# A change to a kernel

A Trainium2 kernel in raw Bass. Each change is traced through the code before it is run; then its result is given, and at the end why.

## The inputs

From the reference program:

~~~python
kernel_name = 'mk_xattn_seq_d4_seqx_r8_e28e34'
~~~

The reference program's inputs, by name, type and shape:

~~~text
x: float32 [128, 64, 128]
ctx_1024: float32 [128, 64, 128]
L0_xattn_Wq: float32 [128, 128]
L0_xattn_bq: float32 [128]
L0_xattn_Wk: float32 [128, 128]
L0_xattn_bk: float32 [128]
L0_xattn_Wv: float32 [128, 128]
L0_xattn_bv: float32 [128]
L0_xattn_Wo: float32 [128, 128]
L0_xattn_bo: float32 [128]
L0_xattn_ln1_g: float32 [128]
L0_xattn_ln1_b: float32 [128]
L0_xattn_W1: float32 [128, 512]
L0_xattn_b1: float32 [512]
L0_xattn_W2: float32 [512, 128]
L0_xattn_b2: float32 [128]
L0_xattn_ln2_g: float32 [128]
L0_xattn_ln2_b: float32 [128]
L1_xattn_Wq: float32 [128, 128]
L1_xattn_bq: float32 [128]
L1_xattn_Wk: float32 [128, 128]
L1_xattn_bk: float32 [128]
L1_xattn_Wv: float32 [128, 128]
L1_xattn_bv: float32 [128]
L1_xattn_Wo: float32 [128, 128]
L1_xattn_bo: float32 [128]
L1_xattn_W1: float32 [128, 512]
L1_xattn_b1: float32 [512]
L1_xattn_W2: float32 [512, 128]
L1_xattn_b2: float32 [128]
L2_xattn_Wt: float32 [128, 128]
L2_xattn_bt: float32 [128]
L2_xattn_Wv: float32 [128, 128]
L2_xattn_bv: float32 [128]
L2_xattn_Wg: float32 [128, 256]
L2_xattn_bg: float32 [128]
L2_xattn_gamma: float32 [128]
L2_xattn_beta: float32 [128]
L3_xattn_wq: float32 [128, 1024]
L3_xattn_wk: float32 [128, 1024]
L3_xattn_wv: float32 [128, 1024]
L3_xattn_wo: float32 [1024, 128]
L3_xattn_norm_w: float32 [128]
~~~

## The kernel

This version passes the check below. Parts that the changes do not touch are left out, as marked.

~~~python
from contextlib import ExitStack
import concourse.bass as bass
from concourse import mybir
F32 = mybir.dt.float32
BF16 = mybir.dt.bfloat16
ALU = mybir.AluOpType
ACT = mybir.ActivationFunctionType
AX = mybir.AxisListType
P = 128
B, L = 128, 64
GB = 8
TOK = GB * L
CH = TOK // P
G = B // GB
FT = 4
PAIRS = 8
LN_EPS = 1e-5
RMS_EPS = 1e-6
SCALE8 = 8.0 ** -0.5
NBANK = 8
NSLOT = 4
NSLOT_T = 2
DEPTH = 4
VEC = {n: i for i, n in enumerate(
    ["bq0", "bk0", "bv0", "bo0", "ln1_g", "ln1_b", "b2_0", "ln2_g", "ln2_b",
     "bq1", "bk1", "bv1", "bo1", "b2_1", "bt", "bvis", "bg", "norm_w"]
    + [f"b1_{l}_{j}" for l in range(2) for j in range(FT)])}
SQ = ["Wq0", "Wk0", "Wv0", "Wo0", "Wq1", "Wk1", "Wv1", "Wo1", "WtT", "WvisT", "WgtT", "WgvT"]
WCOL = {n: i * P for i, n in enumerate(SQ)}
_at = len(SQ) * P
for _n, _w in [("W1_0", 512), ("W2_0", 512), ("W1_1", 512), ("W2_1", 512),
               ("wq3", 1024), ("wk3", 1024), ("wv3", 1024), ("wo3", 1024)]:
    WCOL[_n] = _at
    _at += _w
WCOLS = _at
CCOL = {"ident": 0, "causal": 128, "m_sa": 192, "m_c": 196, "m_a": 200, "m_v": 202}
CCOLS = 202 + 128
def order(phase):
    chain = [("load",)]
    for l in range(2):
        chain += [("qk", l), ("v", l)] + [("pool",), ("vis",), ("gv",)] * (1 - l) +  [("att", l, s) for s in range(GB + DEPTH)] + [("attout", l)]
        if l == 0:
            chain += [("lnT", 0), ("lnZ", 0), ("lnF", 0)]
        chain += [("ffn", l)]
        if l == 0:
            chain += [("lnT", 1), ("lnZ", 1), ("lnF", 1)]
    chain += [("tp",), ("agree",), ("gate", 0), ("gate", 1), ("gate", 2),
              ("lnT", 2), ("lnZ", 2), ("lnY",), ("lnF", 2)]
    last = GB + DEPTH - 1
    finish = [("q3", p) for p in range(PAIRS)] + [("att3", s) for s in range(GB + DEPTH)] \
        + [("out3", k) for k in range(CH)]
    finish_after = {("load",): 3, ("qk", 0): 3, ("v", 0): 2,
                    ("att", 0, last - 2): 1, ("att", 0, last - 1): 1, ("att", 0, last): 1,
                    ("attout", 0): 1, ("lnT", 0): 2, ("lnZ", 0): 1, ("lnF", 0): 1, ("ffn", 0): 1,
                    ("lnT", 1): 2, ("lnZ", 1): 1, ("lnF", 1): 1, ("qk", 1): 1,
                    ("att", 1, last - 2): 1, ("att", 1, last - 1): 1}
    kv = [("k3", p) for p in range(PAIRS)] + [("v3", b) for b in range(GB)]
    kv_after = {("att", 1, last): 1, ("attout", 1): 1, ("ffn", 1): 1, ("tp",): 1, ("agree",): 2,
                ("gate", 0): 2, ("gate", 1): 2, ("gate", 2): 1, ("lnT", 2): 2, ("lnZ", 2): 2, ("lnY",): 1}
    if phase == "last":
        return finish
    weave(chain, kv, kv_after)
    if phase == "body":
        weave(chain, finish, finish_after)
    return chain
def weave(steps, fillers, after):
    assert sum(after.values()) == len(fillers)
    fillers = list(fillers)
    for step, n in after.items():
        i = steps.index(step) + 1
        steps[i:i] = fillers[:n]
        del fillers[:n]
def tiles_of(step):
    kind = step[0]
# ... lines 75 to 86 left out
    if kind in ("lnT", "lnF"):
# ... lines 88 to 98 left out
    if kind in ("gate", "lnZ", "lnY", "pool"):
# ... lines 100 to 102 left out
    if kind in ("k3", "v3", "q3"):
# ... lines 104 to 109 left out
def read_by(tile):
    kind, rest = (tile, ()) if isinstance(tile, str) else (tile[0], tile[1:])
    if kind in ("S", "PT"):
        return {"S": "exp_ready", "PT": "probT_ready"}[kind], GB * rest[0] + rest[1] + 1
    if kind in ("q", "k"):
        return {"q": "qm_ready", "k": "km_ready"}[kind], rest[0] + 1
    if kind in ("v", "O"):
        return {"v": "vm_ready", "O": "ctx_half"}[kind], 2 * rest[0] + rest[1] + 1
    if kind in ("o", "f"):
# ... lines 119 to 125 left out
    if kind in ("k3", "v3", "q3", "S3", "PT3", "O3"):
        name = {"S3": "exp3_ready", "PT3": "prob3T_ready", "O3": "ctx3_ready"}.get(kind, kind + "_ready")
        return name, rest[0] + 1
    return {"xT": "xT_ready", "cT": "cT_ready", "vis": "vis_ready", "gv": "gv_ready", "tp": "tp_ready",
            "gp": "gate_b", "ag": "centred", "y3": "out_ready"}[kind], 1
FINISH_TILES = ("q3", "S3", "PT3", "O3", "y3")
BANKS = {"chain": (0, 1, 2, 3), "fill": (4, 5, 6), "values": (7,)}
def banks_for(tile):
    if tile[0] == "O":
        return "values"
    return "fill" if tile[0] in ("k3", "v3") or is_finish(tile) else "chain"
def is_finish(tile):
    return (tile if isinstance(tile, str) else tile[0]) in FINISH_TILES
class Signal:
    def __init__(self, sem, per_group):
        self.sem, self.per_group = sem, per_group
    def __call__(self, group, n):
        return self.sem, group * self.per_group + n
class Turn:
    ON_BANK, BANK = {}, {}
    TILES = {ph: [t for s in order(ph) for t in tiles_of(s)] for ph in ("first", "body", "last")}
    def __init__(self, phase, j=0):
        self.phase, self.j = phase, j
        self.chain = {"first": 0, "body": j + 1, "last": None}[phase]
        self.finish = {"first": None, "body": j, "last": G - 1}[phase]
        self.before = {"first": lambda b: 0,
                       "body": lambda b: self.uses("first", b) + j * self.uses("body", b),
                       "last": lambda b: self.uses("first", b) + (G - 1) * self.uses("body", b)}[phase]
    def bank_in(self, phase, tile):
        banks = BANKS[banks_for(tile)]
        tiles = [t for t in self.TILES[phase] if banks_for(t) == banks_for(tile)]
        return banks[(tiles.index(tile) - len(tiles)) % len(banks)]
    def on_bank(self, phase, b):
        if (phase, b) not in self.ON_BANK:
            self.ON_BANK[phase, b] = [t for t in self.TILES[phase] if self.bank_in(phase, t) == b]
        return self.ON_BANK[phase, b]
    def fillings(self, phase, b):
        return [t for t in self.on_bank(phase, b) if t[0] != "O"]
    def uses(self, phase, b):
        return len(self.fillings(phase, b))
    def bank(self, tile):
        if (self.phase, tile) not in self.BANK:
            self.BANK[self.phase, tile] = self.bank_in(self.phase, tile)
        return self.BANK[self.phase, tile]
    def filled(self, tile):
        b = self.bank(tile)
        return self.before(b) + self.fillings(self.phase, b).index(tile) + 1
    def previous(self, tile):
        b = self.bank(tile)
        tiles = self.on_bank(self.phase, b)
        i = tiles.index(tile)
        if i:
            old = tiles[i - 1]
            return old, self.finish if is_finish(old) else self.chain
        if self.phase == "first":
            return None, None
        old = self.on_bank("body", b)[-1]
        assert not is_finish(old) and old == self.on_bank("first", b)[-1]
        return old, self.finish
def xattn_sequence_kernel(nc, x, ctx_in, weights, vectors, gamma_rows, beta_rows, constants, out):
    with ExitStack() as stack:
        def sb(name, shape, dt=F32):
            return stack.enter_context(nc.sbuf_tensor(name, shape, dt))
        def sem(name):
            return stack.enter_context(nc.semaphore(name))
        wt = sb("wt", [P, WCOLS])
        vec = sb("vec", [P, len(VEC)])
        cst = sb("cst", [P, CCOLS])
        ident_b = sb("ident_b", [P, P], BF16)
        causal_b = sb("causal_b", [P, L], BF16)
        gamma = sb("gamma", [P, P])
        beta = sb("beta", [P, P])
# ... lines 198 to 203 left out
        ident = cst[:, 0:P]
        def w(name, c0=0, n=P):
            return wt[:, WCOL[name] + c0:WCOL[name] + c0 + n]
        def v(name):
            return vec[:, VEC[name]:VEC[name] + 1]
        def c(name, k=0, n=1):
            return cst[:, CCOL[name] + k:CCOL[name] + k + n]
        x_in = sb("x_in", [P, CH, P])
        c_in = sb("c_in", [P, CH, P])
        y_out = sb("y_out", [P, CH, P])
        xT = sb("xT", [P, TOK])
        cT = sb("cT", [P, TOK])
        Qm = sb("Qm", [P, GB, 4, L])
        Km = sb("Km", [P, GB, 4, L])
        Vm = sb("Vm", [P, GB, P])
        half_ctx = sb("half_ctx", [P, 2, 4, L])
        aT = sb("aT", [P, GB, L])
        fT = sb("fT", [P, TOK])
        x1T = sb("x1T", [P, TOK])
        x2T = sb("x2T", [P, TOK])
        hT = sb("hT", [P, FT, TOK])
        stats = sb("stats", [P, CH, 6])
        stats_wait = sb("stats_wait", [P, 1])
        mv = sb("mv", [P, CH, 2])
# ... lines 228 to 230 left out
        pooled = sb("pooled", [P, GB])
        vis = sb("vis", [P, GB])
        gv = sb("gv", [P, GB])
        tpT = sb("tpT", [P, TOK])
        agree_in = sb("agree_in", [P, TOK])
        amax = sb("amax", [P, GB])
        asum = sb("asum", [P, GB])
        ainv = sb("ainv", [P, GB])
        route = sb("route", [P, TOK])
        gate = sb("gate", [P, TOK])
        y = sb("y", [P, CH, P])
        ynT = sb("ynT", [P, TOK])
        sq = sb("sq", [P, CH, P])
        msum = sb("msum", [P, CH])
        ms_eps = sb("ms_eps", [P, CH])
        rms = sb("rms", [P, CH])
        Q3 = sb("Q3", [P, PAIRS, GB, L])
        K3 = sb("K3", [P, PAIRS, GB, 2, L])
        V3 = sb("V3", [P, GB, PAIRS, 2, L])
        psum = [stack.enter_context(nc.psum_tensor(f"bank{i}", [P, 512], F32)) for i in range(NBANK)]
        bank_filled = [sem(f"bank_filled{i}") for i in range(NBANK)]
        signals = {}
        def signal(name, per_group):
            signals[name] = Signal(sem(name), per_group)
            return signals[name]
        x_loaded = signal("x_loaded", 32)
        y_out_free = signal("y_out_free", 16)
        out_ready = signal("out_ready", 1)
        xT_ready = signal("xT_ready", 1)
        cT_ready = signal("cT_ready", 1)
        qm_ready = signal("qm_ready", 2)
        km_ready = signal("km_ready", 2)
        vm_ready = signal("vm_ready", 4)
        pv_done = signal("pv_done", 16)
# ... lines 265 to 277 left out
        vis_ready = signal("vis_ready", 1)
        gv_ready = signal("gv_ready", 1)
        tp_ready = signal("tp_ready", 1)
# ... lines 281 to 295 left out
        ms_ready = signal("ms_ready", 1)
        rms_ready = signal("rms_ready", 1)
        yn_ready = signal("yn_ready", 1)
        ynT_ready = signal("ynT_ready", 1)
        k3_ready = signal("k3_ready", 8)
        v3_ready = signal("v3_ready", 8)
        q3_ready = signal("q3_ready", 8)
# ... lines 303 to 318 left out
        softmax01 = Softmax("", 2 * GB, SCALE8)
        softmax3 = Softmax("3", GB, 1.0)
        setup_loaded, setup_done = sem("setup_loaded"), sem("setup_done")
        def emptied(turn, tile):
            old, group = turn.previous(tile)
            if old is None:
                return None
            name, n = read_by(old)
            return signals[name](group, n)
        def filled(turn, tile):
            return bank_filled[turn.bank(tile)], turn.filled(tile)
        def run(eng, steps):
            for s in order("first"):
                steps(Turn("first"), s)
            with nc.Fori(0, G - 1, engines=(eng.engine,), hint_back_edge=True) as j:
                turn = Turn("body", j)
                for s in order("body"):
                    steps(turn, s)
            for s in order("last"):
                steps(Turn("last"), s)
        block = stack.enter_context(nc.Block())
        @block.sync
        def _(sp):
            sp.dma_start(wt[:, :], weights).then_inc(setup_loaded, 16)
            for dst, src in ((vec, vectors), (cst, constants), (gamma, gamma_rows)):
                sp.dma_start(dst[:, :], src).then_inc(setup_loaded, 16)
            sp.dma_start(beta[:, :], beta_rows).then_inc(y_out_free.sem, 16)
            def load(group):
                rows = x[bass.ds(group * TOK, TOK), :].rearrange("(c p) f -> p c f", p=P)
                sp.dma_start(x_in[:, :, :], rows).then_inc(x_loaded.sem, 16)
                rows = ctx_in[bass.ds(group * TOK, TOK), :].rearrange("(c p) f -> p c f", p=P)
                sp.dma_start(c_in[:, :, :], rows).then_inc(x_loaded.sem, 16)
            def store(group):
                sp.wait_ge(*out_ready(group, 1))
                rows = out[bass.ds(group * TOK, TOK), :].rearrange("(c p) f -> p c f", p=P)
                sp.dma_start(rows, y_out[:, :, :]).then_inc(y_out_free.sem, 16)
            load(0)
            sp.wait_ge(*xT_ready(0, 1))
            sp.wait_ge(*cT_ready(0, 1))
            load(1)
            with sp.Fori(0, G - 2) as j:
                store(j)
                sp.wait_ge(*xT_ready(j + 1, 1))
                sp.wait_ge(*cT_ready(j + 1, 1))
                load(j + 2)
            store(G - 2)
            store(G - 1)
            sp.wait_ge(y_out_free.sem, 16 * (G + 1))
        @block.tensor
        def _(pe):
            pe.wait_ge(setup_loaded, 16 * 4)
            pe.wait_ge(setup_done, 2)
            def fill(turn, tile, last):
                last.then_inc(bank_filled[turn.bank(tile)], 1)
            def mm(o, lhsT, rhs, start=True, stop=True):
                return nc.tensor.matmul(o, lhsT, rhs, start=start, stop=stop, skip_group_check=True)
            def linear(turn, tile, wname, src, c0=0):
                if emptied(turn, tile):
                    pe.wait_ge(*emptied(turn, tile))
                o = psum[turn.bank(tile)]
                fill(turn, tile, mm(o[:, :], w(wname, c0), src))
            def transpose4(turn, tile, src):
                if emptied(turn, tile):
                    pe.wait_ge(*emptied(turn, tile))
                o = psum[turn.bank(tile)]
                for k in range(CH):
                    last = nc.tensor.transpose(o[:, k * P:(k + 1) * P], src(k), ident)
                fill(turn, tile, last)
# ... lines 387 to 406 left out
            def steps(turn, step):
# ... lines 408 to 412 left out
                elif kind == "qk":
                    l = step[1]
                    if l == 0:
                        pe.wait_ge(*xT_ready(g, 1))
                        pe.wait_ge(*cT_ready(g, 1))
                    else:
                        pe.wait_ge(*ln_out(g, 2))
                    linear(turn, ("q", l), f"Wq{l}", xT[:, :] if l == 0 else x2T[:, :])
                    linear(turn, ("k", l), f"Wk{l}", cT[:, :])
                elif kind == "v":
                    l = step[1]
                    for hf in range(2):
                        if emptied(turn, ("v", l, hf)):
                            pe.wait_ge(*emptied(turn, ("v", l, hf)))
                        o = psum[turn.bank(("v", l, hf))]
                        for i in range(4):
# ... lines 429 to 439 left out
                        tile = ("S", l, b)
# ... lines 441 to 452 left out
                    def values(b):
                        tile = ("O", l, b // 4)
                        if b == 0:
                            pe.wait_ge(*vm_ready(g, 2 * l + 2))
                        if b % 4 == 0 and emptied(turn, tile):
                            pe.wait_ge(*emptied(turn, tile))
                        o = psum[turn.bank(tile)]
                        for t in range(4):
                            last = mm(o[32 * t:32 * t + 32, (b % 4) * P:(b % 4 + 1) * P],
                                      Vm[:, b, 32 * t:32 * t + 32], softmax01.probT[:, b % NSLOT_T, t, :])
                        last.then_inc(pv_done.sem, 1)
# ... lines 464 to 510 left out
                elif kind == "agree":
# ... lines 512 to 514 left out
                    if emptied(turn, "ag"):
                        pe.wait_ge(*emptied(turn, "ag"))
                    o = psum[turn.bank("ag")]
                    fill(turn, "ag", mm(o[:, :], ones[:, :], agree_in[:, :]))
                elif kind == "k3":
                    linear(turn, step, "wk3", cT[:, :], step[1] * P)
                elif kind == "v3":
                    b = step[1]
                    if emptied(turn, step):
                        pe.wait_ge(*emptied(turn, step))
                    o = psum[turn.bank(step)]
                    for c2 in range(2):
                        wv = w("wv3", 0, 1024).rearrange("i (p g d) -> i g p d", g=2, d=L)[:, c2]
                        last = mm(o[64 * c2:64 * c2 + 64, :], cT[:, b * L:(b + 1) * L], wv)
                    fill(turn, step, last)
                elif kind == "q3":
                    pe.wait_ge(*ynT_ready(turn.finish, 1))
                    linear(turn, step, "wq3", ynT[:, :], step[1] * P)
                elif kind == "att3":
                    g3, s = turn.finish, step[1]
                    def scores3(b):
                        if b == 0:
                            pe.wait_ge(*q3_ready(g3, PAIRS))
                            pe.wait_ge(*k3_ready(g3, PAIRS))
                            pe.wait_ge(*v3_ready(g3, GB))
                        tile = ("S3", b)
                        if emptied(turn, tile):
                            pe.wait_ge(*emptied(turn, tile))
                        o = psum[turn.bank(tile)]
                        for t in range(4):
                            for a in range(2):
                                last = mm(o[64 * a:64 * a + 64, t * P:(t + 1) * P], Q3[:, 2 * t + a, b, :],
                                          K3[:, 2 * t + a, b, :, :].rearrange("p g k -> p (g k)"), start=(t == 0))
                        fill(turn, tile, last)
# ... lines 549 to 574 left out
            run(pe, steps)
        @block.scalar
        def _(act):
            act.wait_ge(setup_loaded, 16 * 4)
            act.wait_ge(setup_done, 2)
            def steps(turn, step):
                kind, g = step[0], turn.chain
                if kind == "load":
                    act.wait_ge(*filled(turn, "xT"))
                    o = psum[turn.bank("xT")]
                    nc.scalar.activation(xT[:, :], o[:, :], ACT.Identity).then_inc(xT_ready.sem, 1)
                elif kind == "qk":
                    l = step[1]
                    tile = ("q", l)
                    act.wait_ge(*filled(turn, tile))
                    o = psum[turn.bank(tile)]
                    for k in range(4):
# ... lines 592 to 594 left out
                elif kind in ("att", "att3"):
# ... lines 596 to 598 left out
                    S_, PT_ = (("S3",), ("PT3",)) if three else (("S", step[1]), ("PT", step[1]))
# ... lines 600 to 623 left out
                elif kind == "lnF":
# ... lines 625 to 627 left out
                    if n < 2:
                        dst = (x1T, x2T)[n]
                        nc.scalar.activation(dst[:, :], o[:, :], ACT.Identity, bias=v(f"ln{n + 1}_b"),
                                             scale=v(f"ln{n + 1}_g")).then_inc(ln_out.sem, 1)
                    else:
                        nc.scalar.activation(ynT[:, :], o[:, :], ACT.Identity,
                                             scale=v("norm_w")).then_inc(ynT_ready.sem, 1)
                elif kind == "lnZ" and step[1] == 2:
                    act.wait_ge(*y_ready(g, 1))
                    for k in range(CH):
                        last = nc.scalar.activation(sq[:, k, :], y[:, k, :], ACT.Square, scale=P ** -0.5,
                                                    accum_out=msum[:, k:k + 1])
                    last.then_inc(square_done.sem, 1)
                elif kind == "ffn":
# ... lines 642 to 666 left out
                elif kind == "k3":
                    p = step[1]
                    act.wait_ge(*filled(turn, step))
                    o = psum[turn.bank(step)]
                    for c2 in range(2):
                        h = slice(64 * c2, 64 * c2 + 64)
                        last = nc.scalar.activation(K3[h, p, :, c2, :], o[h, :].rearrange("d (b k) -> d b k", b=GB),
                                                    ACT.Identity)
                    last.then_inc(k3_ready.sem, 1)
                elif kind == "v3":
                    b = step[1]
                    act.wait_ge(*filled(turn, step))
                    o = psum[turn.bank(step)]
                    for c2 in range(2):
                        h = slice(64 * c2, 64 * c2 + 64)
                        last = nc.scalar.activation(V3[h, b, :, c2, :], o[h, :].rearrange("k (p d) -> k p d", p=PAIRS),
                                                    ACT.Identity)
                    last.then_inc(v3_ready.sem, 1)
            run(act, steps)
        @block.gpsimd
        def _(pool):
            pool.memset(V3[:, :, :, :, :], 0.0)
            pool.memset(half[:, :], -0.5)
            pool.memset(ln_eps[:, :], LN_EPS)
            pool.memset(rms_eps[:, :], RMS_EPS)
            pool.memset(ones[:, :], 1.0).then_inc(setup_done, 1)
            pool.wait_ge(setup_done, 2)
            def steps(turn, step):
                kind, g = step[0], turn.chain
                if kind in ("att", "att3"):
                    three = kind == "att3"
                    s = step[-1]
                    sm, grp, n0 = (softmax3, turn.finish, 0) if three else (softmax01, g, GB * step[1])
                    if 0 <= s - 2 < GB:
                        b = s - 2
                        pool.wait_ge(*sm.rinv_ready(grp, n0 + b + 1))
                        pr = sm.prob[:, b % NSLOT]
                        ri = sm.rinv[:, b % NSLOT, :].unsqueeze(2).broadcast_to([P, 8, L])
                        nc.gpsimd.tensor_tensor(pr, pr, ri, ALU.mult).then_inc(sm.norm_ready.sem, 1)
                elif kind == "lnT":
                    n = step[1]
                    pool.wait_ge(*mv_ready(g, n + 1))
                    nc.gpsimd.tensor_tensor(var_eps[:, :], mv[:, :, 1], ln_eps[:, :], ALU.add)\
                        .then_inc(var_ready.sem, 1)
                    pool.wait_ge(*var_ready(g, n + 1))
                    nc.gpsimd.tensor_tensor(rstd[:, :], var_eps[:, :], half[:, :], ALU.pow)\
                        .then_inc(rstd_ready.sem, 1)
                elif kind == "lnY":
                    pool.wait_ge(*square_done(g, 1))
                    nc.gpsimd.tensor_tensor(ms_eps[:, :], msum[:, :], rms_eps[:, :], ALU.add)\
                        .then_inc(ms_ready.sem, 1)
                    pool.wait_ge(*ms_ready(g, 1))
                    nc.gpsimd.tensor_tensor(rms[:, :], ms_eps[:, :], half[:, :], ALU.pow)\
                        .then_inc(rms_ready.sem, 1)
            run(pool, steps)
        @block.vector
        def _(dve):
            dve.memset(K3[:, :, :, :, :], 0.0)
            dve.wait_ge(setup_loaded, 16 * 4)
            dve.tensor_copy(ident_b[:, :], ident)
            dve.tensor_copy(causal_b[:, :], c("causal", 0, L))
            for l in range(2):
                dve.tensor_scalar(bqm[:, l, :], c("m_sa", 0, 4), v(f"bq{l}"), None, ALU.mult)
            dve.tensor_scalar(bg_half[:, :], v("bg"), 0.5, None, ALU.mult).then_inc(setup_done, 1)
            dve.wait_ge(setup_done, 2)
            def seqs(ap):
                return ap.rearrange("p (b q) -> p b q", b=GB)
            def over_tokens(ap):
                return ap[:, :].unsqueeze(2).broadcast_to([P, GB, L])
            def steps(turn, step):
                kind, g = step[0], turn.chain
                if kind == "load":
                    dve.wait_ge(*filled(turn, "cT"))
                    o = psum[turn.bank("cT")]
                    nc.vector.tensor_copy(cT[:, :], o[:, :]).then_inc(cT_ready.sem, 1)
                elif kind == "qk":
                    l = step[1]
                    dve.wait_ge(*filled(turn, ("k", l)))
                    o = psum[turn.bank(("k", l))]
                    for k in range(4):
# ... lines 747 to 810 left out
                elif kind == "lnZ":
# ... lines 812 to 818 left out
                    last.then_inc(z_ready.sem, 1)
                    if n == 2:
                        dve.wait_ge(*z_ready(g, 3))
                        nc.vector.tensor_tensor(y[:, :, :], z[:, :, :],
                                                gamma[:, :].unsqueeze(1).broadcast_to([P, CH, P]), ALU.mult)\
                            .then_inc(y_a.sem, 1)
                        dve.wait_ge(*y_a(g, 1))
                        dve.wait_ge(y_out_free.sem, 16)
                        nc.vector.tensor_tensor(y[:, :, :], y[:, :, :],
                                                beta[:, :].unsqueeze(1).broadcast_to([P, CH, P]), ALU.add)\
                            .then_inc(y_ready.sem, 1)
# ... lines 830 to 832 left out
                    for k in range(CH):
                        last = nc.vector.tensor_scalar(z[:, k, :], y[:, k, :], rms[:, k:k + 1], None, ALU.mult)
                    last.then_inc(yn_ready.sem, 1)
                elif kind == "ffn":
                    l = step[1]
                    dve.wait_ge(*filled(turn, ("f", l)))
                    o = psum[turn.bank(("f", l))]
                    if l == 0:
# ... lines 841 to 896 left out
                elif kind == "out3" and step[1] == CH - 1:
                    dve.wait_ge(*filled(turn, "y3"))
                    o = psum[turn.bank("y3")]
                    dve.wait_ge(*y_out_free(turn.finish, 16))
                    nc.vector.tensor_tensor(y_out[:, :, :], o[:, :].rearrange("p (c f) -> p c f", c=CH),
                                            y[:, :, :], ALU.add).then_inc(out_ready.sem, 1)
            run(dve, steps)
def kernel(**inputs):
    import numpy as np
    import concourse.bacc as bacc
    from concourse.bass_utils import run_bass_kernel_spmd
    a = {k: np.asarray(val) for k, val in inputs.items()}
    l0, l1, l2, l3 = (lambda n: a["L0_xattn_" + n]), (lambda n: a["L1_xattn_" + n]), \
        (lambda n: a["L2_xattn_" + n]), (lambda n: a["L3_xattn_" + n])
    def rows_to_columns(m):
        n = m.shape[0] // P
        return m.reshape(n, P, m.shape[1]).transpose(1, 0, 2).reshape(P, -1)
    mats = {"Wq0": l0("Wq"), "Wk0": l0("Wk"), "Wv0": l0("Wv"), "Wo0": l0("Wo"),
            "Wq1": l1("Wq"), "Wk1": l1("Wk"), "Wv1": l1("Wv"), "Wo1": l1("Wo"),
            "WtT": l2("Wt").T, "WvisT": l2("Wv").T, "WgtT": l2("Wg")[:, :P].T, "WgvT": l2("Wg")[:, P:].T,
            "W1_0": l0("W1"), "W2_0": rows_to_columns(l0("W2")), "W1_1": l1("W1"), "W2_1": rows_to_columns(l1("W2")),
            "wq3": l3("wq"), "wk3": l3("wk"), "wv3": l3("wv"), "wo3": rows_to_columns(l3("wo"))}
    weights = np.ascontiguousarray(np.concatenate([mats[n] for n in WCOL], axis=1))
    vecs = {"bq0": l0("bq"), "bk0": l0("bk"), "bv0": l0("bv"), "bo0": l0("bo"), "ln1_g": l0("ln1_g"),
            "ln1_b": l0("ln1_b"), "b2_0": l0("b2"), "ln2_g": l0("ln2_g"), "ln2_b": l0("ln2_b"),
            "bq1": l1("bq"), "bk1": l1("bk"), "bv1": l1("bv"), "bo1": l1("bo"), "b2_1": l1("b2"),
            "bt": l2("bt"), "bvis": l2("bv"), "bg": l2("bg"), "norm_w": l3("norm_w")}
    for l, b1 in enumerate((l0("b1"), l1("b1"))):
        for j in range(FT):
            vecs[f"b1_{l}_{j}"] = b1[j * P:(j + 1) * P]
    vectors = np.ascontiguousarray(np.stack([vecs[n] for n in VEC], axis=1))
    f = np.arange(P)
    t, am, c2 = f // 32, (f // 16) % 2, (f // 8) % 2
    q, k = np.arange(P)[:, None] % L, np.arange(L)[None, :]
    constants = np.zeros((P, CCOLS), np.float32)
    constants[:, 0:P] = np.eye(P)
    constants[:, CCOL["causal"]:CCOL["causal"] + L] = np.where((k < q) | (q == 0), 0.0, -1e30)
    for i in range(4):
        constants[:, CCOL["m_sa"] + i] = (t // 2 == i // 2) & (am == i % 2)
        constants[:, CCOL["m_c"] + i] = (t % 2 == i // 2) & (c2 == i % 2)
    for i in range(2):
        constants[:, CCOL["m_a"] + i] = am == i
    constants[:, CCOL["m_v"]:CCOL["m_v"] + P] = c2[None, :] == (np.arange(P) // L)[:, None]
    arrays = {"x": np.ascontiguousarray(a["x"]).reshape(B * L, P),
              "ctx": np.ascontiguousarray(a["ctx_1024"]).reshape(B * L, P),
              "weights": weights, "vectors": vectors,
              "gamma": np.ascontiguousarray(np.broadcast_to(l2("gamma"), (P, P))),
              "beta": np.ascontiguousarray(np.broadcast_to(l2("beta"), (P, P))),
              "constants": constants}
    nc = bacc.Bacc("TRN2", target_bir_lowering=False, num_devices=1)
    args = [nc.dram_tensor("in_" + n, m.shape, mybir.dt.from_np(m.dtype), kind="ExternalInput").ap()
            for n, m in arrays.items()]
    args.append(nc.dram_tensor("out", (B * L, P), F32, kind="ExternalOutput").ap())
    xattn_sequence_kernel(nc, *args)
    r = run_bass_kernel_spmd(nc, [{"in_" + n: m for n, m in arrays.items()}], core_ids=[0])
    return r.results[0]["out"].reshape(B, L, P)
~~~

## The check

Each version is built for the chip and then run in the instruction-level simulator with its race detector on. The run must end, and the outputs must be finite and agree with the reference within bounds. A version can fail by a data race, a semaphore race, a deadlock, NaN or inf, wrong values, a read of memory that it has not written, or a refusal by the build. The simulator fills memory that was never written with NaN and refuses most reads of bytes that still belong to an earlier tile.

## Change 1, to the kernel above

~~~diff
--- before.py
+++ after.py
@@ -2,6 +2,7 @@
 import concourse.bass as bass
 from concourse import mybir
 F32 = mybir.dt.float32
+F32R = mybir.dt.float32r
 BF16 = mybir.dt.bfloat16
 ALU = mybir.AluOpType
 ACT = mybir.ActivationFunctionType
@@ -25,14 +26,15 @@
     ["bq0", "bk0", "bv0", "bo0", "ln1_g", "ln1_b", "b2_0", "ln2_g", "ln2_b",
      "bq1", "bk1", "bv1", "bo1", "b2_1", "bt", "bvis", "bg", "norm_w"]
     + [f"b1_{l}_{j}" for l in range(2) for j in range(FT)])}
-SQ = ["Wq0", "Wk0", "Wv0", "Wo0", "Wq1", "Wk1", "Wv1", "Wo1", "WtT", "WvisT", "WgtT", "WgvT"]
+SQ = ["Wq0", "Wv0", "Wo0", "Wq1", "Wv1", "Wo1", "WtT", "WvisT", "WgtT", "WgvT"]
 WCOL = {n: i * P for i, n in enumerate(SQ)}
 _at = len(SQ) * P
-for _n, _w in [("W1_0", 512), ("W2_0", 512), ("W1_1", 512), ("W2_1", 512),
-               ("wq3", 1024), ("wk3", 1024), ("wv3", 1024), ("wo3", 1024)]:
+for _n, _w in [("W1_0", 512), ("W2_0", 512), ("W1_1", 512), ("W2_1", 512), ("wo3", 1024)]:
     WCOL[_n] = _at
     _at += _w
 WCOLS = _at
+SPLIT = {"Wk0": 0, "Wk1": 128, "wk3": 256, "wv3": 1280, "wq3": 2304}
+SPLIT_COLS = 3328
 CCOL = {"ident": 0, "causal": 128, "m_sa": 192, "m_c": 196, "m_a": 200, "m_v": 202}
 CCOLS = 202 + 128
 def order(phase):
@@ -126,7 +128,7 @@
     if kind in ("k3", "v3", "q3", "S3", "PT3", "O3"):
         name = {"S3": "exp3_ready", "PT3": "prob3T_ready", "O3": "ctx3_ready"}.get(kind, kind + "_ready")
         return name, rest[0] + 1
-    return {"xT": "xT_ready", "cT": "cT_ready", "vis": "vis_ready", "gv": "gv_ready", "tp": "tp_ready",
+    return {"xT": "xT_ready", "cT": "c_low_ready", "vis": "vis_ready", "gv": "gv_ready", "tp": "tp_ready",
             "gp": "gate_b", "ag": "centred", "y3": "out_ready"}[kind], 1
 FINISH_TILES = ("q3", "S3", "PT3", "O3", "y3")
 BANKS = {"chain": (0, 1, 2, 3), "fill": (4, 5, 6), "values": (7,)}
@@ -182,13 +184,15 @@
         old = self.on_bank("body", b)[-1]
         assert not is_finish(old) and old == self.on_bank("first", b)[-1]
         return old, self.finish
-def xattn_sequence_kernel(nc, x, ctx_in, weights, vectors, gamma_rows, beta_rows, constants, out):
+def xattn_sequence_kernel(nc, x, ctx_in, weights, split_weights, vectors, gamma_rows, beta_rows, constants, out):
     with ExitStack() as stack:
         def sb(name, shape, dt=F32):
             return stack.enter_context(nc.sbuf_tensor(name, shape, dt))
         def sem(name):
             return stack.enter_context(nc.semaphore(name))
         wt = sb("wt", [P, WCOLS])
+        w_high = sb("w_high", [P, SPLIT_COLS], F32R)
+        w_low = sb("w_low", [P, SPLIT_COLS], F32R)
         vec = sb("vec", [P, len(VEC)])
         cst = sb("cst", [P, CCOLS])
         ident_b = sb("ident_b", [P, P], BF16)
@@ -204,15 +208,19 @@
         ident = cst[:, 0:P]
         def w(name, c0=0, n=P):
             return wt[:, WCOL[name] + c0:WCOL[name] + c0 + n]
+        def w_split(name, c0=0, n=P):
+            at = SPLIT[name] + c0
+            return w_high[:, at:at + n], w_low[:, at:at + n]
         def v(name):
             return vec[:, VEC[name]:VEC[name] + 1]
         def c(name, k=0, n=1):
             return cst[:, CCOL[name] + k:CCOL[name] + k + n]
         x_in = sb("x_in", [P, CH, P])
         c_in = sb("c_in", [P, CH, P])
-        y_out = sb("y_out", [P, CH, P])
         xT = sb("xT", [P, TOK])
         cT = sb("cT", [P, TOK])
+        c_high = sb("c_high", [P, TOK + L], F32R)
+        c_low = sb("c_low", [P, TOK + L], F32R)
         Qm = sb("Qm", [P, GB, 4, L])
         Km = sb("Km", [P, GB, 4, L])
         Vm = sb("Vm", [P, GB, P])
@@ -221,7 +229,7 @@
         fT = sb("fT", [P, TOK])
         x1T = sb("x1T", [P, TOK])
         x2T = sb("x2T", [P, TOK])
-        hT = sb("hT", [P, FT, TOK])
+        hT = Km[:, :, :, :].rearrange("p b c k -> p (b c k)").rearrange("p (j n) -> p j n", j=FT)
         stats = sb("stats", [P, CH, 6])
         stats_wait = sb("stats_wait", [P, 1])
         mv = sb("mv", [P, CH, 2])
@@ -231,22 +239,21 @@
         pooled = sb("pooled", [P, GB])
         vis = sb("vis", [P, GB])
         gv = sb("gv", [P, GB])
-        tpT = sb("tpT", [P, TOK])
-        agree_in = sb("agree_in", [P, TOK])
+        tpT, agree_in, route, gate = (
+            Qm[:, :, :, :].rearrange("p b a q -> p (b a q)")[:, i * TOK:(i + 1) * TOK] for i in range(4))
         amax = sb("amax", [P, GB])
         asum = sb("asum", [P, GB])
         ainv = sb("ainv", [P, GB])
-        route = sb("route", [P, TOK])
-        gate = sb("gate", [P, TOK])
         y = sb("y", [P, CH, P])
-        ynT = sb("ynT", [P, TOK])
-        sq = sb("sq", [P, CH, P])
+        yn_high = sb("yn_high", [P, TOK], F32R)
+        yn_low = sb("yn_low", [P, TOK], F32R)
         msum = sb("msum", [P, CH])
         ms_eps = sb("ms_eps", [P, CH])
         rms = sb("rms", [P, CH])
         Q3 = sb("Q3", [P, PAIRS, GB, L])
         K3 = sb("K3", [P, PAIRS, GB, 2, L])
         V3 = sb("V3", [P, GB, PAIRS, 2, L])
+        w_stage = K3[:, :, :, :, :].rearrange("p a b c k -> p (a b c k)")[:, 0:SPLIT_COLS]
         psum = [stack.enter_context(nc.psum_tensor(f"bank{i}", [P, 512], F32)) for i in range(NBANK)]
         bank_filled = [sem(f"bank_filled{i}") for i in range(NBANK)]
         signals = {}
@@ -254,10 +261,12 @@
             signals[name] = Signal(sem(name), per_group)
             return signals[name]
         x_loaded = signal("x_loaded", 32)
-        y_out_free = signal("y_out_free", 16)
+        y_free = signal("y_free", 16)
         out_ready = signal("out_ready", 1)
         xT_ready = signal("xT_ready", 1)
         cT_ready = signal("cT_ready", 1)
+        c_high_ready = signal("c_high_ready", 1)
+        c_low_ready = signal("c_low_ready", 1)
         qm_ready = signal("qm_ready", 2)
         km_ready = signal("km_ready", 2)
         vm_ready = signal("vm_ready", 4)
@@ -296,6 +305,7 @@
         ms_ready = signal("ms_ready", 1)
         rms_ready = signal("rms_ready", 1)
         yn_ready = signal("yn_ready", 1)
+        yn_high_ready = signal("yn_high_ready", 1)
         ynT_ready = signal("ynT_ready", 1)
         k3_ready = signal("k3_ready", 8)
         v3_ready = signal("v3_ready", 8)
@@ -319,6 +329,8 @@
         softmax01 = Softmax("", 2 * GB, SCALE8)
         softmax3 = Softmax("3", GB, 1.0)
         setup_loaded, setup_done = sem("setup_loaded"), sem("setup_done")
+        split_loaded, w_high_ready, w_low_ready = sem("split_loaded"), sem("w_high_ready"), sem("w_low_ready")
+        keys_cleared = sem("keys_cleared")
         def emptied(turn, tile):
             old, group = turn.previous(tile)
             if old is None:
@@ -342,7 +354,8 @@
             sp.dma_start(wt[:, :], weights).then_inc(setup_loaded, 16)
             for dst, src in ((vec, vectors), (cst, constants), (gamma, gamma_rows)):
                 sp.dma_start(dst[:, :], src).then_inc(setup_loaded, 16)
-            sp.dma_start(beta[:, :], beta_rows).then_inc(y_out_free.sem, 16)
+            sp.dma_start(w_stage, split_weights).then_inc(split_loaded, 16)
+            sp.dma_start(beta[:, :], beta_rows).then_inc(y_free.sem, 16)
             def load(group):
                 rows = x[bass.ds(group * TOK, TOK), :].rearrange("(c p) f -> p c f", p=P)
                 sp.dma_start(x_in[:, :, :], rows).then_inc(x_loaded.sem, 16)
@@ -351,19 +364,19 @@
             def store(group):
                 sp.wait_ge(*out_ready(group, 1))
                 rows = out[bass.ds(group * TOK, TOK), :].rearrange("(c p) f -> p c f", p=P)
-                sp.dma_start(rows, y_out[:, :, :]).then_inc(y_out_free.sem, 16)
+                sp.dma_start(rows, y[:, :, :]).then_inc(y_free.sem, 16)
             load(0)
             sp.wait_ge(*xT_ready(0, 1))
-            sp.wait_ge(*cT_ready(0, 1))
+            sp.wait_ge(*c_low_ready(0, 1))
             load(1)
             with sp.Fori(0, G - 2) as j:
                 store(j)
                 sp.wait_ge(*xT_ready(j + 1, 1))
-                sp.wait_ge(*cT_ready(j + 1, 1))
+                sp.wait_ge(*c_low_ready(j + 1, 1))
                 load(j + 2)
             store(G - 2)
             store(G - 1)
-            sp.wait_ge(y_out_free.sem, 16 * (G + 1))
+            sp.wait_ge(y_free.sem, 16 * (G + 1))
         @block.tensor
         def _(pe):
             pe.wait_ge(setup_loaded, 16 * 4)
@@ -377,6 +390,15 @@
                     pe.wait_ge(*emptied(turn, tile))
                 o = psum[turn.bank(tile)]
                 fill(turn, tile, mm(o[:, :], w(wname, c0), src))
+            def split_mm(o, lhsT, rhs):
+                mm(o, lhsT[0], rhs[0], stop=False)
+                mm(o, lhsT[0], rhs[1], start=False, stop=False)
+                return mm(o, lhsT[1], rhs[0], start=False)
+            def split_linear(turn, tile, wname, src, c0=0):
+                if emptied(turn, tile):
+                    pe.wait_ge(*emptied(turn, tile))
+                o = psum[turn.bank(tile)]
+                fill(turn, tile, split_mm(o[:, :], w_split(wname, c0), src))
             def transpose4(turn, tile, src):
                 if emptied(turn, tile):
                     pe.wait_ge(*emptied(turn, tile))
@@ -414,11 +436,14 @@
                     l = step[1]
                     if l == 0:
                         pe.wait_ge(*xT_ready(g, 1))
-                        pe.wait_ge(*cT_ready(g, 1))
                     else:
                         pe.wait_ge(*ln_out(g, 2))
                     linear(turn, ("q", l), f"Wq{l}", xT[:, :] if l == 0 else x2T[:, :])
-                    linear(turn, ("k", l), f"Wk{l}", cT[:, :])
+                    if l == 0:
+                        pe.wait_ge(*c_low_ready(g, 1))
+                        if turn.phase == "first":
+                            pe.wait_ge(w_low_ready, 1)
+                    split_linear(turn, ("k", l), f"Wk{l}", (c_high[:, 0:TOK], c_low[:, 0:TOK]))
                 elif kind == "v":
                     l = step[1]
                     for hf in range(2):
@@ -517,19 +542,18 @@
                     o = psum[turn.bank("ag")]
                     fill(turn, "ag", mm(o[:, :], ones[:, :], agree_in[:, :]))
                 elif kind == "k3":
-                    linear(turn, step, "wk3", cT[:, :], step[1] * P)
+                    split_linear(turn, step, "wk3", (c_high[:, 0:TOK], c_low[:, 0:TOK]), step[1] * P)
                 elif kind == "v3":
                     b = step[1]
+                    two = slice(b * L, b * L + P)
                     if emptied(turn, step):
                         pe.wait_ge(*emptied(turn, step))
                     o = psum[turn.bank(step)]
-                    for c2 in range(2):
-                        wv = w("wv3", 0, 1024).rearrange("i (p g d) -> i g p d", g=2, d=L)[:, c2]
-                        last = mm(o[64 * c2:64 * c2 + 64, :], cT[:, b * L:(b + 1) * L], wv)
-                    fill(turn, step, last)
+                    fill(turn, step, split_mm(o[:, :], (c_high[:, two], c_low[:, two]),
+                                              w_split("wv3", b % 2 * TOK, TOK)))
                 elif kind == "q3":
                     pe.wait_ge(*ynT_ready(turn.finish, 1))
-                    linear(turn, step, "wq3", ynT[:, :], step[1] * P)
+                    split_linear(turn, step, "wq3", (yn_high[:, :], yn_low[:, :]), step[1] * P)
                 elif kind == "att3":
                     g3, s = turn.finish, step[1]
                     def scores3(b):
@@ -575,6 +599,8 @@
             run(pe, steps)
         @block.scalar
         def _(act):
+            act.wait_ge(split_loaded, 16)
+            nc.scalar.activation(w_high[:, :], w_stage, ACT.Identity).then_inc(w_high_ready, 1)
             act.wait_ge(setup_loaded, 16 * 4)
             act.wait_ge(setup_done, 2)
             def steps(turn, step):
@@ -583,6 +609,11 @@
                     act.wait_ge(*filled(turn, "xT"))
                     o = psum[turn.bank("xT")]
                     nc.scalar.activation(xT[:, :], o[:, :], ACT.Identity).then_inc(xT_ready.sem, 1)
+                    act.wait_ge(*filled(turn, "cT"))
+                    o = psum[turn.bank("cT")]
+                    nc.scalar.activation(c_high[:, 0:TOK], o[:, :], ACT.Identity)
+                    nc.scalar.activation(c_high[:, TOK:TOK + L], o[:, 0:L], ACT.Identity)\
+                        .then_inc(c_high_ready.sem, 1)
                 elif kind == "qk":
                     l = step[1]
                     tile = ("q", l)
@@ -630,12 +661,12 @@
                         nc.scalar.activation(dst[:, :], o[:, :], ACT.Identity, bias=v(f"ln{n + 1}_b"),
                                              scale=v(f"ln{n + 1}_g")).then_inc(ln_out.sem, 1)
                     else:
-                        nc.scalar.activation(ynT[:, :], o[:, :], ACT.Identity,
-                                             scale=v("norm_w")).then_inc(ynT_ready.sem, 1)
+                        nc.scalar.activation(yn_high[:, :], o[:, :], ACT.Identity,
+                                             scale=v("norm_w")).then_inc(yn_high_ready.sem, 1)
                 elif kind == "lnZ" and step[1] == 2:
                     act.wait_ge(*y_ready(g, 1))
                     for k in range(CH):
-                        last = nc.scalar.activation(sq[:, k, :], y[:, k, :], ACT.Square, scale=P ** -0.5,
+                        last = nc.scalar.activation(z[:, k, :], y[:, k, :], ACT.Square, scale=P ** -0.5,
                                                     accum_out=msum[:, k:k + 1])
                     last.then_inc(square_done.sem, 1)
                 elif kind == "ffn":
@@ -667,20 +698,24 @@
                 elif kind == "k3":
                     p = step[1]
                     act.wait_ge(*filled(turn, step))
+                    if turn.phase == "first" and p == 0:
+                        act.wait_ge(keys_cleared, 1)
                     o = psum[turn.bank(step)]
                     for c2 in range(2):
                         h = slice(64 * c2, 64 * c2 + 64)
-                        last = nc.scalar.activation(K3[h, p, :, c2, :], o[h, :].rearrange("d (b k) -> d b k", b=GB),
-                                                    ACT.Identity)
+                        own = (slice(0, 4, 3), slice(1, 3))[c2]
+                        last = nc.scalar.activation(
+                            K3[h, p].rearrange("d (m e) g k -> d m (e g) k", e=2)[:, :, own, :],
+                            o[h, :].rearrange("d (m e k) -> d m e k", e=2, k=L), ACT.Identity)
                     last.then_inc(k3_ready.sem, 1)
                 elif kind == "v3":
                     b = step[1]
                     act.wait_ge(*filled(turn, step))
                     o = psum[turn.bank(step)]
-                    for c2 in range(2):
-                        h = slice(64 * c2, 64 * c2 + 64)
-                        last = nc.scalar.activation(V3[h, b, :, c2, :], o[h, :].rearrange("k (p d) -> k p d", p=PAIRS),
-                                                    ACT.Identity)
+                    for half_of in range(2):
+                        h = slice(64 * half_of, 64 * half_of + 64)
+                        last = nc.scalar.activation(V3[h, (b + half_of) % GB, :, b % 2, :],
+                                                    o[h, :].rearrange("k (p d) -> k p d", p=PAIRS), ACT.Identity)
                     last.then_inc(v3_ready.sem, 1)
             run(act, steps)
         @block.gpsimd
@@ -690,6 +725,8 @@
             pool.memset(ln_eps[:, :], LN_EPS)
             pool.memset(rms_eps[:, :], RMS_EPS)
             pool.memset(ones[:, :], 1.0).then_inc(setup_done, 1)
+            pool.wait_ge(w_low_ready, 1)
+            pool.memset(K3[:, :, :, :, :], 0.0).then_inc(keys_cleared, 1)
             pool.wait_ge(setup_done, 2)
             def steps(turn, step):
                 kind, g = step[0], turn.chain
@@ -721,13 +758,14 @@
             run(pool, steps)
         @block.vector
         def _(dve):
-            dve.memset(K3[:, :, :, :, :], 0.0)
             dve.wait_ge(setup_loaded, 16 * 4)
             dve.tensor_copy(ident_b[:, :], ident)
             dve.tensor_copy(causal_b[:, :], c("causal", 0, L))
             for l in range(2):
                 dve.tensor_scalar(bqm[:, l, :], c("m_sa", 0, 4), v(f"bq{l}"), None, ALU.mult)
             dve.tensor_scalar(bg_half[:, :], v("bg"), 0.5, None, ALU.mult).then_inc(setup_done, 1)
+            dve.wait_ge(w_high_ready, 1)
+            dve.tensor_tensor(w_low[:, :], w_stage, w_high[:, :], ALU.subtract).then_inc(w_low_ready, 1)
             dve.wait_ge(setup_done, 2)
             def seqs(ap):
                 return ap.rearrange("p (b q) -> p b q", b=GB)
@@ -739,6 +777,10 @@
                     dve.wait_ge(*filled(turn, "cT"))
                     o = psum[turn.bank("cT")]
                     nc.vector.tensor_copy(cT[:, :], o[:, :]).then_inc(cT_ready.sem, 1)
+                    dve.wait_ge(*c_high_ready(g, 1))
+                    nc.vector.tensor_tensor(c_low[:, 0:TOK], o[:, :], c_high[:, 0:TOK], ALU.subtract)
+                    nc.vector.tensor_tensor(c_low[:, TOK:TOK + L], o[:, 0:L], c_high[:, TOK:TOK + L], ALU.subtract)\
+                        .then_inc(c_low_ready.sem, 1)
                 elif kind == "qk":
                     l = step[1]
                     dve.wait_ge(*filled(turn, ("k", l)))
@@ -819,11 +861,11 @@
                     last.then_inc(z_ready.sem, 1)
                     if n == 2:
                         dve.wait_ge(*z_ready(g, 3))
+                        dve.wait_ge(*y_free(g, 16))
                         nc.vector.tensor_tensor(y[:, :, :], z[:, :, :],
                                                 gamma[:, :].unsqueeze(1).broadcast_to([P, CH, P]), ALU.mult)\
                             .then_inc(y_a.sem, 1)
                         dve.wait_ge(*y_a(g, 1))
-                        dve.wait_ge(y_out_free.sem, 16)
                         nc.vector.tensor_tensor(y[:, :, :], y[:, :, :],
                                                 beta[:, :].unsqueeze(1).broadcast_to([P, CH, P]), ALU.add)\
                             .then_inc(y_ready.sem, 1)
@@ -833,6 +875,11 @@
                     for k in range(CH):
                         last = nc.vector.tensor_scalar(z[:, k, :], y[:, k, :], rms[:, k:k + 1], None, ALU.mult)
                     last.then_inc(yn_ready.sem, 1)
+                elif kind == "lnF" and step[1] == 2:
+                    dve.wait_ge(*yn_high_ready(g, 1))
+                    o = psum[turn.bank(step)]
+                    nc.vector.scalar_tensor_tensor(yn_low[:, :], o[:, :], v("norm_w"), yn_high[:, :],
+                                                   ALU.mult, ALU.subtract).then_inc(ynT_ready.sem, 1)
                 elif kind == "ffn":
                     l = step[1]
                     dve.wait_ge(*filled(turn, ("f", l)))
@@ -897,8 +944,7 @@
                 elif kind == "out3" and step[1] == CH - 1:
                     dve.wait_ge(*filled(turn, "y3"))
                     o = psum[turn.bank("y3")]
-                    dve.wait_ge(*y_out_free(turn.finish, 16))
-                    nc.vector.tensor_tensor(y_out[:, :, :], o[:, :].rearrange("p (c f) -> p c f", c=CH),
+                    nc.vector.tensor_tensor(y[:, :, :], o[:, :].rearrange("p (c f) -> p c f", c=CH),
                                             y[:, :, :], ALU.add).then_inc(out_ready.sem, 1)
             run(dve, steps)
 def kernel(**inputs):
@@ -915,8 +961,11 @@
             "Wq1": l1("Wq"), "Wk1": l1("Wk"), "Wv1": l1("Wv"), "Wo1": l1("Wo"),
             "WtT": l2("Wt").T, "WvisT": l2("Wv").T, "WgtT": l2("Wg")[:, :P].T, "WgvT": l2("Wg")[:, P:].T,
             "W1_0": l0("W1"), "W2_0": rows_to_columns(l0("W2")), "W1_1": l1("W1"), "W2_1": rows_to_columns(l1("W2")),
-            "wq3": l3("wq"), "wk3": l3("wk"), "wv3": l3("wv"), "wo3": rows_to_columns(l3("wo"))}
+            "wq3": l3("wq"), "wk3": l3("wk"),
+            "wv3": l3("wv").reshape(P, PAIRS, 2, L).transpose(0, 2, 1, 3).reshape(P, -1),
+            "wo3": rows_to_columns(l3("wo"))}
     weights = np.ascontiguousarray(np.concatenate([mats[n] for n in WCOL], axis=1))
+    split_weights = np.ascontiguousarray(np.concatenate([mats[n] for n in SPLIT], axis=1))
     vecs = {"bq0": l0("bq"), "bk0": l0("bk"), "bv0": l0("bv"), "bo0": l0("bo"), "ln1_g": l0("ln1_g"),
             "ln1_b": l0("ln1_b"), "b2_0": l0("b2"), "ln2_g": l0("ln2_g"), "ln2_b": l0("ln2_b"),
             "bq1": l1("bq"), "bk1": l1("bk"), "bv1": l1("bv"), "bo1": l1("bo"), "b2_1": l1("b2"),
@@ -939,7 +988,7 @@
     constants[:, CCOL["m_v"]:CCOL["m_v"] + P] = c2[None, :] == (np.arange(P) // L)[:, None]
     arrays = {"x": np.ascontiguousarray(a["x"]).reshape(B * L, P),
               "ctx": np.ascontiguousarray(a["ctx_1024"]).reshape(B * L, P),
-              "weights": weights, "vectors": vectors,
+              "weights": weights, "split_weights": split_weights, "vectors": vectors,
               "gamma": np.ascontiguousarray(np.broadcast_to(l2("gamma"), (P, P))),
               "beta": np.ascontiguousarray(np.broadcast_to(l2("beta"), (P, P))),
               "constants": constants}
~~~

### Trace

1. Diff, in order.
- F32R is added. `SQ`, `WCOL` and `SPLIT` move five matrices out of `wt`.
- `read_by("cT")` becomes `c_low_ready`.
- New buffers: `w_high`, `w_low`, `c_high`, `c_low`, `yn_high`, `yn_low`.
- Removed buffers: `y_out`, `ynT`, `sq`. `hT` aliases `Km`; `tpT`, `agree_in`, `route`, `gate` alias `Qm`; `w_stage` aliases `K3`.
- Semaphores: `y_free`, `c_high_ready`, `c_low_ready`, `yn_high_ready`, `split_loaded`, `w_high_ready`, `w_low_ready`, `keys_cleared`.
- SP loads the split weights and stores from `y`.
- PE gains `split_mm`; k, k3, v3 and q3 use it.
- ACT makes the high parts, squares into `z`, and writes K3 and V3 in a new layout.
- Pool clears K3. DVE makes the low parts and adds in place into `y`.
- Host: `wv3` is permuted and `split_weights` added.

2. Space and offsets. `wt` goes from 1536+2048+4096 = 7680 columns to 1280+2048+1024 = 4352, saving 13312 bytes. The removed or aliased buffers are 2048 (`y_out`) + 8192 (`hT`) + 4·2048 + 2048 (`ynT`) + 2048 (`sq`) = 22528. Saved: 35840. Added: 2·13312 + 2·2304 + 2·2048 = 35328. The total shrinks by 512 bytes. `SPLIT` offsets 0, 128, 256, 1280, 2304 plus 1024 end at 3328, matching the concatenation order. `setup_loaded` still receives wt, vec, cst, gamma: 64.

3. Setup order. Could K3 be cleared while it is still staging? The DMA fills `w_stage`, 3328 of 8192 columns. ACT waits 16 and writes `w_high`; DVE waits `w_high_ready` and reads stage and high into `w_low`; Pool waits `w_low_ready` before `memset(K3...)`. ACT's read precedes `w_high_ready`, so it is covered too. ACT's first K3 write has `act.wait_ge(keys_cleared, 1)`. Pool and DVE both increment `setup_done` before their new waits, and ACT's first instruction needs only the DMA, so there is no cycle. PE waits `w_low_ready` at the first qk, before any split product.

4. Context split. Who orders cT's readers? DVE copies bank to `cT`; ACT writes 512+64 columns of `c_high`, then `c_high_ready`; DVE waits it and writes both pieces of `c_low`, then `c_low_ready`. The bank is released on that last signal, which covers all readers. PE lost `cT_ready` but waits `c_low_ready`, incremented by a later DVE instruction. Overwriting next group needs `filled(cT)`, issued by PE after the previous k3 and v3 matmuls; the Trainium skill's TensorE page says matmuls complete in program order.

5. Same bank, two engines. Both `dve.wait_ge(*filled(turn, "cT"))` and `act.wait_ge(*filled(turn, "cT"))` open at once, so DVE's `tensor_copy` and ACT's first activation may read one bank together. The Trainium skill's PSUM page says such reads collide on silicon, read against read included. Nothing in the printed lines orders them. No bytes are written by either side in PSUM, so it is not a conflict of values; whether the check's detector counts read with read is not settled by the code. This stays open as the main risk.

6. v3 by hand. b=0: columns 0:128, sequences 0 and 1, weights g=0. Writes V3[0:64, 0, :, 0] and V3[64:128, 1, :, 0]. b=1: g=1, V3[0:64, 1, :, 1] and V3[64:128, 2, :, 1]. b=7: columns 448:576, within 576; the last 64 are sequence 0; V3[64:128, 0, :, 1]. So even sequences have g=0 low and g=1 high, odd ones the reverse. All 16 blocks are written, and the other blocks stay zero from Pool's memset.

7. K3 must match. `(e g)` merges since the e step is 128 and the g step 64. c2=0 takes indices 0 and 3: even sequence slot 0, odd slot 1. c2=1 takes 1 and 2: even slot 1, odd slot 0. Thus an odd sequence's slot 0 has head 1's keys, as V3's low partitions have head 1's values. The score product spans all 128 contraction rows with zeros in the other head. Each shape is 64×4×2×64 on both sides. values3 is partly left out; the printed layout agrees under the old contraction.

8. The permuted `wv3` is [P, 2, PAIRS, L]; offset `b % 2 * TOK` selects g with 512 columns, in (p d) order, as ACT's rearrange reads. `split_mm` starts once and accumulates twice, full bank, 128 output partitions. Dropping low·low loses only a second-order term. Each F32R operand is written as F32R by ACT or DVE.

9. `hT` over `Km`. In ffn 0 an h tile is filled after PE's scores of layer 0; only then is hT written. Km for layer 1 is written after `filled(("k", 1))`, behind ffn 0's matmuls in PE order. The next group's k0 is behind ffn 1. The ffn lines are partly left out. Closed on PE order.

10. Aliases over `Qm`. `tp` follows layer 1 scores on PE, and tpT, agree_in, route and gate come from it. The next Qm write needs `filled(("q", 0))`, behind PE's lnF 2 transposes, which need `yn_ready`, behind DVE's gate work. The gate step lines are left out; the chain holds for the steps as ordered.

11. `y` as output. g=0 waits 16: beta. Body j, chain j+1, waits 16(j+1)+16: beta and stores 0..j. Store j waits `out_ready(j)`, from out3 in body j; all finish steps are woven by `("att", 1, last - 1)`, earlier than lnZ 2. The last group, 15, waits 256; the final SP wait is 16·17 = 272. Two stores never overlap, so `y_free` is unambiguous. The out3 add reads and writes the same elements of `y`, and ACT's square read lies behind rms. No cycle.

12. `z` as square output. ACT waits `y_ready`, which follows DVE's read of z. DVE's rewrite comes after lines left out; its operand `rms` comes from Pool behind `square_done`.

13. lnF 2. ACT writes `yn_high`, DVE waits `yn_high_ready`, reads the bank and computes o·norm_w − high, one PSUM and one SBUF tensor, then `ynT_ready`. PE's q3 waits that. The bank's release in `read_by` is partly left out. The ACT and DVE reads here are ordered.

14. Weighing. Dependencies, counts, layout and space close. The riskiest new access is ACT's cT bank read beside DVE's copy; its release is closed by `c_low_ready`, but the overlap of the two reads is not. Since neither read changes bytes, the forecast is a pass, with B as the alternative.

Verdict before the run: it passes the check (chance of passing: 72 in 100).

### Result

The version failed with a data race.

~~~text
PsumBankConflict: PSUM bank conflict (core 0): Activation READ(bank0) and the earlier DVE READ(bank0) both use PSUM bank 0, partitions 0-31, and nothing orders them: the earlier instruction is DVE instruction #7 and engine Activation is only synchronized with DVE instructions through #5.
Prior Instruction I-2654 : DVE TensorCopy wait:S[bank_filled0]>=1 out=[dt.float32@cT_set:[[512, 128], [1, 512]]] in=[dt.float32@bank0_set:[[512, 128], [1, 512]]]  update:S[cT_ready]++1
Current Instruction I-1804 : ACT Activation wait:S[bank_filled0]>=1 out=[dt.float32r@c_high_set:[[576, 128], [1, 512]]] in=[dt.float32@bank0_set:[[512, 128], [1, 512]], 0, 1, 0] func=ActivationFunctionType.Identity 
~~~

## Trying a fix

Step 5 found this fault and left it open. The message's Activation READ(bank0) is ACT's first `c_high` activation, and DVE instruction #7 is the `tensor_copy` into `cT`. Both wait only for `bank_filled0` >= 1, and ACT is synchronized with DVE only through #5. ACT needs a wait on `cT_ready`, which #7 increments.

~~~diff
--- before.py
+++ after.py
@@ -611,4 +611,5 @@
                     nc.scalar.activation(xT[:, :], o[:, :], ACT.Identity).then_inc(xT_ready.sem, 1)
                     act.wait_ge(*filled(turn, "cT"))
+                    act.wait_ge(*cT_ready(g, 1))
                     o = psum[turn.bank("cT")]
                     nc.scalar.activation(c_high[:, 0:TOK], o[:, :], ACT.Identity)
~~~

DVE's copy increments `cT_ready` before ACT touches the bank, and DVE's subtractions already wait for `c_high_ready`, so the three groups of reads take turns. The count is g + 1 with one increment per group. DVE's copy needs nothing from this ACT step, so no cycle arises, and no space is added. The printed `lnF` reads are already ordered. The remaining risk is a second fault that the first one hid, in the aliases, the new layouts or float32r values. Chance of passing: 82 in 100.

The patched version passed the check.

The run confirms that a wait on `cT_ready` before ACT's reads orders the pair, and no second fault showed in the check; the patched version was not run on a chip. The patch cures the fault: the two engines now read the bank in turn. It gives up the overlap of DVE's `cT` copy with ACT's first `c_high` read, and every part of the change is kept.

## Why change 1 failed

The rule that decides the case is a PSUM rule: accesses by two engines to one bank and 32-partition quadrant that nothing orders are a bank conflict, as the message reports, read against read included; the Trainium skill's PSUM page says that two such accesses at the same time collide. Before the change only DVE read cT's bank, so a wait on the fill was enough.

A chip can be harmed too, whenever the two reads overlap in time: the page reports error status 1004 and mostly wrong data for colliding ScalarE and VectorE reads on trn2.

The trace in hindsight. Step 5 found the exact pair and then left it open: "whether the check's detector counts read with read is not settled by the code". Step 14 turned that into a pass because "neither read changes bytes". Both leaned on an ordinary memory-race notion, although step 5 had just cited the page's rule that reads collide. Step 5's "so it is not a conflict of values" is false for trn2, where colliding readers can get wrong data although nothing writes the bank. The run's result shows that the detector reports such a PSUM bank conflict, as a data race. The pair of waits that step 5 quotes was enough to forecast this failure.

Step 2's arithmetic and step 13's ordering of the ACT and DVE reads in `lnF` 2 hold.

To carry over. When a change makes a second engine read a PSUM tile, check that one engine's read is ordered after the completion of the other's, directly or through a chain of waits; a shared wait on the fill does not order the two reads, and unordered reads by two engines on one bank and quadrant are a conflict.
